# A change to a kernel

A Trainium2 kernel in raw Bass. Each change is traced through the code before it is run; then its result is given, and at the end why.

## The inputs

From the reference program:

~~~python
kernel_name = 'mk_decoder_postln_d1_seqx_r8_56c187'
~~~

The reference program's inputs, by name, type and shape:

~~~text
x: float32 [16, 128, 128]
ctx_1024: float32 [16, 128, 128]
L0_attn_W_Q: float32 [16, 64, 128]
L0_attn_b_Q: float32 [16, 64]
L0_attn_W_K: float32 [16, 64, 128]
L0_attn_b_K: float32 [16, 64]
L0_attn_W_V: float32 [16, 64, 128]
L0_attn_b_V: float32 [16, 64]
L0_attn_W_O: float32 [16, 128, 64]
L0_attn_b_O: float32 [128]
L0_xattn_Wq: float32 [1024, 128]
L0_xattn_bq: float32 [1024]
L0_xattn_Wk: float32 [1024, 128]
L0_xattn_bk: float32 [1024]
L0_xattn_Wv: float32 [1024, 128]
L0_xattn_bv: float32 [1024]
L0_xattn_Wo: float32 [128, 1024]
L0_xattn_bo: float32 [128]
L0_ffn_routing_token: float32 [128]
L0_ffn_light_gamma: float32 [128]
L0_ffn_light_w1: float32 [128, 64]
L0_ffn_light_b1: float32 [64]
L0_ffn_light_w2: float32 [64, 128]
L0_ffn_light_b2: float32 [128]
L0_ffn_heavy_gamma: float32 [128]
L0_ffn_heavy_w1: float32 [128, 512]
L0_ffn_heavy_b1: float32 [512]
L0_ffn_heavy_w2: float32 [512, 128]
L0_ffn_heavy_b2: float32 [128]
~~~

## The kernel

This version passes the check below. Parts that the changes do not touch are left out, as marked.

~~~python
from contextlib import ExitStack
import concourse.bass as bass
from concourse import mybir
B, T, D = 16, 128, 128
H, DH = 16, 64
HD = H * DH
NC = HD // 128
HALF = T // 2
IH, J, K = 2, 4, 8
K2 = 4
FH, FL = 512, 64
NF = FH // 128 + 1
FP = NF * 128
GB = 4
BANK = 512
EPS = 1e-5
NG = B // GB
WARM_PRODUCTS = 12
def build(nc, x_nat, x_t, ctx_t, w_qk, w_v, w_o, b_qk, b_v, b_o,
          w2_q, w2_k, w2_v, w2_o, b2_q, b2_k, b2_v, b2_o,
          w_up, g_light, g_heavy, w_down, b_up, bd_light, bd_heavy,
          ident_in, perm_in, mask_in, own_j_in, out):
    fp32 = mybir.dt.float32
    fp32r = mybir.dt.float32r
    ALU = mybir.AluOpType
    ACT = mybir.ActivationFunctionType
    AX = mybir.AxisListType
    ctx = ExitStack()
    with ctx:
        def sb(name, shape, dtype=fp32):
            return ctx.enter_context(nc.sbuf_tensor(name, shape, dtype))
        def sem(name):
            return ctx.enter_context(nc.semaphore(name))
# ... lines 34 to 61 left out
        xg, xg_hi, xg_lo = sb("xg", [128, GB * T]), sb("xg_hi", [128, GB * T], fp32r), sb("xg_lo", [128, GB * T], fp32r)
        cg, cg_hi, cg_lo = sb("cg", [128, GB * T]), sb("cg_hi", [128, GB * T], fp32r), sb("cg_lo", [128, GB * T], fp32r)
        xres = [sb(f"xres{i}", [T, D]) for i in range(2)]
        qt = sb("qt", [128, NC * GB * T])
# ... lines 66 to 102 left out
        rn = sb("rn", [T, 1])
        xn = sb("xn", [T, D])
        x2b = sb("x2b", [T, B * D])
        xnt = sb("xnt", [128, B * T])
        ht = [[tile[:, c * GB * T:(c + 1) * GB * T] for c in range(first, first + NF)] for tile, first in ((qt, 0), (kt, 1))]
        t3 = kt[:, 0:GB * D]
        st3 = sb("st3", [T, GB * 6])
        mv3 = sb("mv3", [T, GB * 2])
        ve3 = sb("ve3", [T, GB])
        rs3 = sb("rs3", [T, GB])
        wqk, wv, wv2 = pt, x2b, v2
        wup = x2b[:, (B - 5) * D:(B - 5) * D + FP]
        fx_hi, fx_lo = [xg_hi, cg_hi], [xg_lo, cg_lo]
        ps = ctx.enter_context(nc.psum_tensor("ps", [128, 8 * BANK], fp32))
        def bank(n, cols=BANK, banks=1):
            return ps[:, n * BANK:n * BANK + (banks - 1) * BANK + cols]
        T_BANK = [7, 0, 1, 6]
        V_BANK = [7, 0]
        PV_BANK = [1, 6]
        S_BANK = [7, 0, 1, 6]
        V2, O, PT2, PV2, Q2, O2, S2 = [2, 3], 4, 5, [4, 5], [2, 3], 2, 4
        X1T, X2T = 7, 0
        BLOCK_BANKS = {blk: [2, 3, 4, 5] for blk in "ABCDEF"}
        FIRST_BANKS = S_BANK
        def dve_count(group, blk, r):
            return 8 * group + 2 * "ABCD".index(blk) + r + 1
        def act_count(group, blk, r):
            return 8 * group + 2 * "ABCD".index(blk) + r - 1
        def k2_dve_count(group, blk, r):
            if group == 0:
                return 4 * "EF".index(blk) + r + 1
            return 4 * group + 4 + 2 * "EF".index(blk) + r + 1
        def k2_act_count(group, blk, r):
            return 4 * group - 4 + 2 * "EF".index(blk) + r - 1
        def k2_unit(blk, r):
            return 4 * "EF".index(blk) + r
        def pt_part(u):
            half, e = u // 2, u % 2
            return (pt[:, half * 8 * T:(half + 1) * 8 * T].rearrange("p (h e q) -> p e h q", h=8, e=2)[:, e],
                    bank(T_BANK[u]).rearrange("p (h q) -> p h q", h=8))
        def ot2_half(k2):
            return (ot2[:, k2 * K2 * 128:(k2 + 1) * K2 * 128].rearrange("p (k h e) -> p e k h", k=K2, h=H),
                    bank(PV2[k2]).rearrange("p (e k h) -> p e k h", k=K2, h=H))
        H_BANK = [0, 7, 0, 7, 0, 3, 7, 0, 3, 7, 0, 3, 7, 0, 3, 7, 0, 3, 7, 0]
        Y_BANK, LAST_Y_BANK = [1, 6, 1], [6, 2, 4, 5]
# ... lines 148 to 163 left out
        in_mask, in_own_j = sem("in_mask"), sem("in_own_j")
        in_wo2 = sem("in_wo2")
        in_bo2 = sem("in_bo2")
        in_ffn = sem("in_ffn")
# ... lines 168 to 170 left out
        f_hi, f_lo = sem("f_hi"), sem("f_lo")
        mm_qk, mm_v, mm_s, mm_t, mm_pv, mm_o = (sem(n) for n in ("mm_qk", "mm_v", "mm_s", "mm_t", "mm_pv", "mm_o"))
        mm_x1t, mm_k2, mm_q2, mm_v2, mm_s2 = (sem(n) for n in ("mm_x1t", "mm_k2", "mm_q2", "mm_v2", "mm_s2"))
        mm_pt2, mm_pv2, mm_o2, mm_x2t = (sem(n) for n in ("mm_pt2", "mm_pv2", "mm_o2", "mm_x2t"))
        mm_h, mm_y = sem("mm_h"), sem("mm_y")
# ... lines 176 to 181 left out
        q2_ready, v2s_ready, s2_ready = (sem(n) for n in ("q2_ready", "v2s_ready", "s2_ready"))
        mx2_ready, sub2_ready, exp2_ready, sum2_ready, inv2_ready, p2_ready = (
            sem(n) for n in ("mx2_ready", "sub2_ready", "exp2_ready", "sum2_ready", "inv2_ready", "p2_ready"))
        pb_ready, ot2_by_act, ot2_by_dve = sem("pb_ready"), sem("ot2_by_act"), sem("ot2_by_dve")
# ... lines 186 to 194 left out
        FIRST_LOOPED, LAST_LOOPED, LAST = 3, 14, B + 1
        def run_steps(eng, step):
            for s in range(FIRST_LOOPED):
                step(s, s // 2, s // GB, s % GB, s < B, 1 <= s <= B, s >= 2)
            with eng.Fori(0, (LAST_LOOPED + 1 - FIRST_LOOPED) // GB) as i:
                for n in range(FIRST_LOOPED, FIRST_LOOPED + GB):
                    step(GB * i + n, GB // 2 * i + n // 2, i + n // GB, n % GB, True, True, True)
            for s in range(LAST_LOOPED + 1, B):
                step(s, s // 2, s // GB, s % GB, s < B, 1 <= s <= B, s >= 2)
        def s_late(s):
            return not isinstance(s, int) or s > 2
        def looped(s):
            return not isinstance(s, int) or FIRST_LOOPED <= s <= LAST_LOOPED
        QK_PARTS = [slice(0, 256), slice(256, BANK)] + [slice(u * BANK, (u + 1) * BANK) for u in range(1, 4)]
        HALVES = [slice(0, BANK), slice(BANK, 2 * BANK)]
        SPLITS = ([(wqk, wqk_hi, wqk_lo, cols, loaded) for cols, loaded in zip(QK_PARTS, in_wqk)] +
# ... lines 211 to 265 left out
        def _(pool):
# ... lines 267 to 279 left out
            def minus_max2(s):
                pool.wait_ge(mx2_ready, s - 1)
                nc.gpsimd.tensor_tensor(s2v, s2v, mx2[:].unsqueeze(2).to_broadcast([128, IH * K, H]),
                                        ALU.subtract).then_inc(sub2_ready, 1)
            def over_sum2(s):
                pool.wait_ge(inv2_ready, s - 1)
                nc.gpsimd.tensor_tensor(p2[:].rearrange("p (i g) -> p i g", g=H), s2v,
                                        inv2[:].unsqueeze(2).to_broadcast([128, IH * K, H]), ALU.mult).then_inc(p2_ready, 1)
            def rstd2(s):
                pool.wait_ge(mv2_ready, s - 1)
                nc.gpsimd.tensor_tensor(ve2[:], mv2[:, 1:2], eps[:, 0:1], ALU.add).then_inc(ve2_ready, 1)
                pool.wait_ge(ve2_ready, s - 1)
                nc.gpsimd.tensor_tensor(rs2[:], ve2[:], minus_half[:, 0:1], ALU.pow).then_inc(rs2_ready, 1)
            def rstd1(s, b_par):
                pool.wait_ge(mv1_ready, s)
                nc.gpsimd.tensor_tensor(ve1[:], mv1[:, 1:2], eps[:, 0:1], ALU.add).then_inc(ve1_ready, 1)
                pool.wait_ge(ve1_ready, s)
                nc.gpsimd.tensor_tensor(rs1[:], ve1[:], minus_half[:, 0:1], ALU.pow).then_inc(rs1_ready, 1)
            def x1_biased(s, b_par):
                if isinstance(s, int) and s == 1:
                    pool.wait_ge(in_bo2, 16)
                pool.wait_ge(x1_ready, s)
                nc.gpsimd.tensor_tensor(x1b[b_par][:], x1[:], bo2_row[:], ALU.add).then_inc(x1b_ready, 1)
            def rms2(s):
                pool.wait_ge(ssm_ready, s - 1)
                nc.gpsimd.tensor_tensor(rn[:], ssm[:], minus_half[:, 0:1], ALU.pow).then_inc(rn_ready, 1)
                nc.gpsimd.tensor_tensor(x2b[:, bass.ds((s - 2) * D, D)], x2[:], bdl_row[:], ALU.add).then_inc(x2b_ready, 1)
            def over_sum(s, half):
                pool.wait_ge(inv_ready, 2 * s + half + 1)
                ph = p[:, half * 8 * T:(half + 1) * 8 * T].rearrange("q (h k) -> q h k", h=8)
                nc.gpsimd.tensor_tensor(ph, ph, row_inv[:, 8 * half:8 * half + 8].unsqueeze(2).to_broadcast([T, 8, T]),
                                        ALU.mult).then_inc(p_ready, 1)
            def step(s, h, g, phase, a, bc, d):
# ... lines 313 to 333 left out
                if isinstance(s, int) and s == 2:
                    pool.wait_ge(wup_split, 1)
                    nc.gpsimd.tensor_tensor(wup_lo[:], wup, wup_hi[:].bitcast(fp32), ALU.subtract).then_inc(wup_split, 1)
                if isinstance(s, int) and s == 1:
                    pool.wait_ge(in_ffn, 7 * 16)
# ... lines 339 to 349 left out
            def rstd3(n, cols):
                pool.wait_ge(mv3_ready, n + 1)
                nc.gpsimd.tensor_tensor(ve3[:, cols], mv3[:].rearrange("p (b m) -> p b m", m=2)[:, cols, 1], eps[:, cols], ALU.add).then_inc(ve3_ready, 1)
                pool.wait_ge(ve3_ready, n + 1)
                nc.gpsimd.tensor_tensor(rs3[:, cols], ve3[:, cols], minus_half[:, cols], ALU.pow).then_inc(rs3_ready, 1)
# ... lines 355 to 362 left out
        def _(act):
            act.dma_start(bqk[:], b_qk).then_inc(in_bqk, 16)
            act.dma_start(xres[0][:], x_nat[0]).then_inc(in_xres[0], 16)
            def split_hi(n):
                tile, hi, _, cols, loaded = SPLITS[n]
                act.wait_ge(loaded, 16)
                nc.scalar.activation(hi[:, cols], tile[:, cols], ACT.Copy).then_inc(w_hi, 1)
            def x_high(group):
                act.wait_ge(in_xg, 16 * group + 16)
                nc.scalar.activation(xg_hi[:], xg[:], ACT.Copy).then_inc(x_hi, 1)
            def c_high(group):
                act.wait_ge(in_cg, 16 * group + 16)
                nc.scalar.activation(cg_hi[:], cg[:], ACT.Copy).then_inc(c_hi, 1)
            def qk_out(group, blk, banks=None):
                banks = banks or BLOCK_BANKS[blk]
                for r in (2, 3):
                    u = 4 * "ABCD".index(blk) + r
                    dst = (qt if u < NC else kt)[:, (u % NC) * GB * T:(u % NC + 1) * GB * T]
                    act.wait_ge(mm_qk, 16 * group + u + 1)
                    nc.scalar.activation(dst, bank(banks[r]), ACT.Identity, bias=bqk[:, u:u + 1],
                                         scale=DH ** -0.5 if u < NC else 1.0).then_inc(qk_by_act, 1)
            def k2_out(group, blk):
                for r in (2, 3):
                    c = k2_unit(blk, r)
                    act.wait_ge(mm_k2, 8 * group + c + 1)
                    for i in range(2):
                        hd = 2 * c + i
                        dst = kb[:].rearrange("p (t g) -> p t g", g=H)[:, :, hd]
                        last = nc.scalar.activation(dst, bank(BLOCK_BANKS[blk][r])[:, i * 256:(i + 1) * 256], ACT.Identity,
                                                    bias=bk2[:, hd:hd + 1])
                    last.then_inc(k2_by_act, 1)
            def exp2(s):
                act.wait_ge(sub2_ready, s - 1)
                nc.scalar.activation(s2[:], s2[:], ACT.Exp, scale=DH ** -0.5).then_inc(exp2_ready, 1)
            def regrouped(s):
                act.wait_ge(mm_pv2, 2 * (s - 2) + 2)
                dst, src = ot2_half(0)
                nc.scalar.activation(dst, src, ACT.Copy).then_inc(ot2_by_act, 1)
            def normed_x2(s):
                act.wait_ge(rn_ready, s - 1)
                nc.scalar.activation(xn[:], x2[:], ACT.Copy, scale=rn[:, 0:1]).then_inc(xn_ready, 1)
            def x2_transposed(s, where):
                act.wait_ge(mm_x2t, s - 1)
                nc.scalar.activation(xnt[:, bass.ds((s - 2) * T, T)], bank(where, T), ACT.Copy).then_inc(xnt_ready, 1)
            def f_high(g):
                act.wait_ge(xnt_ready, GB * g + GB)
                if g == 0:
                    act.wait_ge(mm_v, 2 * B)
                if g == 1:
                    act.wait_ge(mm_v2, 2 * B)
                if g > 1:
                    act.wait_ge(mm_h, NF * (g - 1))
                nc.scalar.activation(fx_hi[g % 2][:], xnt[:, g * GB * T:(g + 1) * GB * T], ACT.Copy).then_inc(f_hi, 1)
            def gelu(n):
                g, c = n // NF, n % NF
                act.wait_ge(mm_h, n + 1)
                nc.scalar.activation(ht[g % 2][c], bank(H_BANK[n]), ACT.Gelu, bias=bup[:, c:c + 1]).then_inc(ht_ready, 1)
            def step(s, h, g, phase, a, bc, d):
                par, b_par = phase % 2, 1 - phase % 2
                def transposed(u):
                    act.wait_ge(mm_t, 4 * s + u + 1 if u < 2 else 4 * s - 4 + u + 1)
                    dst, src = pt_part(u)
                    nc.scalar.activation(dst, src, ACT.Copy).then_inc(pt_ready, 1)
                def exponentials(q):
                    act.wait_ge(max_ready, 4 * s + q + 1)
                    for pos in range(4):
                        hd = 8 * (q // 2) + 2 * pos + q % 2
                        last = nc.scalar.activation(p[:, hd * T:(hd + 1) * T], bank(S_BANK[q])[:, pos * T:(pos + 1) * T], ACT.Exp,
                                                    bias=neg_max[:, hd:hd + 1], accum_out=row_sum[:, hd:hd + 1])
                    last.then_inc(exp_ready, 1)
                def values_out(s, par):
                    for u in range(2):
                        act.wait_ge(mm_v, 2 * s + u + 1)
                        nc.scalar.activation(v[par][:, u * BANK:(u + 1) * BANK], bank(V_BANK[u]), ACT.Copy).then_inc(v_ready, 1)
                static = isinstance(s, int)
                if static and s == 0:
                    split_hi(0)
                    x_high(0)
                    split_hi(1)
                    split_hi(2)
                    split_hi(3)
                    act.wait_ge(bq_scaled, 1)
                    qk_out(0, "A", FIRST_BANKS)
                    qk_out(0, "B")
                    split_hi(4)
                projecting = phase < 2 and a
                if bc:
                    transposed(2)
                    transposed(3)
                if phase == 0 and a and bc:
                    qk_out(g, "B")
                if phase == 1 and a and not static:
                    k2_out(g, "E")
                if d and projecting:
                    exp2(s)
                if phase == 0 and a:
                    qk_out(g, "C")
                if phase == 0 and a:
                    qk_out(g, "D")
                if static and s == 0:
                    split_hi(5)
                    split_hi(6)
                if phase == 1 and a and not static:
                    k2_out(g, "F")
                if a and bc:
                    values_out(s, par)
                if d and not projecting:
                    exp2(s)
                if a:
# ... lines 472 to 475 left out
                if bc:
                    act.wait_ge(mm_x1t, s)
                    nc.scalar.activation(x1t[:], bank(X1T, T), ACT.Copy).then_inc(x1t_ready, 1)
                if not static or s > 2:
                    x2_transposed(s - 1, X2T)
                if a:
                    exponentials(2)
                if phase == 0 and bc and a:
                    act.wait_ge(mm_v2, 2 * s)
                    c_high(g)
                if phase == 3 and not static:
                    act.wait_ge(mm_v, 2 * s + 2)
                    x_high(g + 1)
                if static and s == B - 1:
                    f_high(0)
                if d:
                    regrouped(s)
                if a:
                    exponentials(3)
                if static and s == 2:
                    act.wait_ge(wup_scaled, 2)
                    nc.scalar.activation(wup_hi[:], wup, ACT.Copy).then_inc(wup_split, 1)
                if static and s == 0:
                    values_out(0, 0)
                    c_high(0)
                    split_hi(7)
                    split_hi(8)
                if a:
                    transposed(0)
                    transposed(1)
                if phase == 3 and not static:
                    qk_out(g + 1, "A")
            run_steps(act, step)
            for u in (2, 3):
                act.wait_ge(mm_t, 4 * (B - 1) + u + 1)
                dst, src = pt_part(u)
                nc.scalar.activation(dst, src, ACT.Copy).then_inc(pt_ready, 1)
            exp2(B)
            act.wait_ge(in_ffn, 7 * 16)
            gelu(0)
            gelu(1)
            f_high(1)
            gelu(2)
            act.wait_ge(mm_x1t, B)
            nc.scalar.activation(x1t[:], bank(X1T_TAIL, T), ACT.Copy).then_inc(x1t_ready, 1)
            normed_x2(B - 1)
            regrouped(B)
            gelu(3)
            x2_transposed(B - 1, X2T_TAIL[0])
            gelu(4)
            f_high(2)
            nc.scalar.activation(spare[:], warm[:, 0:1], ACT.Exp).then_inc(spare_set, 1)
            exp2(LAST)
# ... lines 529 to 538 left out
            x2_transposed(LAST, X2T_TAIL[2])
            f_high(3)
            for n in range(11, NF * NG):
                gelu(n)
        @block.vector
        def _(dve):
            nc.vector.memset(warm[:], 0.0).then_inc(warm_set, 1)
            s2v = s2[:].rearrange("p (i g) -> p i g", g=H)
            def split_lo(n):
                tile, hi, lo, cols, _ = SPLITS[n]
                dve.wait_ge(w_hi, n + 1)
                nc.vector.tensor_tensor(lo[:, cols], tile[:, cols], hi[:, cols].bitcast(fp32), ALU.subtract).then_inc(w_lo, 1)
            def x_low(group):
                dve.wait_ge(x_hi, group + 1)
                nc.vector.tensor_tensor(xg_lo[:], xg[:], xg_hi[:].bitcast(fp32), ALU.subtract).then_inc(x_lo, 1)
            def c_low(group):
                dve.wait_ge(c_hi, group + 1)
                nc.vector.tensor_tensor(cg_lo[:], cg[:], cg_hi[:].bitcast(fp32), ALU.subtract).then_inc(c_lo, 1)
            def qk_out(group, blk, banks=None):
                banks = banks or BLOCK_BANKS[blk]
                for r in (0, 1):
                    u = 4 * "ABCD".index(blk) + r
                    dst = (qt if u < NC else kt)[:, (u % NC) * GB * T:(u % NC + 1) * GB * T]
                    dve.wait_ge(mm_qk, 16 * group + u + 1)
                    nc.vector.tensor_scalar(dst, bank(banks[r]), DH ** -0.5 if u < NC else 1.0, bqk[:, u:u + 1],
                                            ALU.mult, ALU.add).then_inc(qk_by_dve, 1)
            def k2_out(group, blk, units=(0, 1)):
                for r in units:
                    c = k2_unit(blk, r)
                    dve.wait_ge(mm_k2, 8 * group + c + 1)
                    dst = kb[:].rearrange("p (t g) -> p t g", g=H)[:, :, 2 * c:2 * c + 2]
                    nc.vector.tensor_tensor(dst, bank(BLOCK_BANKS[blk][r]).rearrange("p (i t) -> p t i", i=2),
                                            bk2[:, 2 * c:2 * c + 2].unsqueeze(1).to_broadcast([128, GB * HALF, 2]),
                                            ALU.add).then_inc(k2_by_dve, 1)
            def regrouped(s):
                dve.wait_ge(mm_pv2, 2 * (s - 2) + 2)
                dst, src = ot2_half(1)
                nc.vector.tensor_copy(dst, src).then_inc(ot2_by_dve, 1)
            def max2(s):
                dve.wait_ge(s2_ready, s - 1)
                nc.vector.reduce_max(mx2[:], s2v, AX.X).then_inc(mx2_ready, 1)
            def sums2(s):
                dve.wait_ge(exp2_ready, s - 1)
                nc.vector.reduce_sum(sum2[:], s2v, AX.X).then_inc(sum2_ready, 1)
            def inverse_sums2(s):
                dve.wait_ge(sum2_ready, s - 1)
                nc.vector.reciprocal(inv2[:], sum2[:]).then_inc(inv2_ready, 1)
            def block_diagonal(s, ih):
                dve.wait_ge(mm_pt2, s - 1)
                o = pb[:, ih * 512:(ih + 1) * 512].rearrange("p (q k h) -> p q k h", q=2 * J, k=K2)
                i = bank(PT2)[:, ih * 128:(ih + 1) * 128].rearrange("p (q h) -> p q h", h=H)
                nc.vector.tensor_tensor(o, i.unsqueeze(2).to_broadcast([128, 2 * J, K2, H]),
                                        mask[:].unsqueeze(1).unsqueeze(3).to_broadcast([128, 2 * J, K2, H]),
                                        ALU.mult).then_inc(pb_ready, 1)
            def stats2(s, par):
                dve.wait_ge(mm_o2, s - 1)
                dve.wait_ge(x1b_ready, s - 1)
                nc.vector.tensor_tensor(t2[:], bank(O2, D), x1b[par][:], ALU.add).then_inc(sum2x_ready, 1)
                dve.wait_ge(sum2x_ready, s - 1)
                nc.vector.bn_stats(st2[:], t2[:]).then_inc(stats2_ready, 1)
                dve.wait_ge(bq_scaled, 1)
                dve.wait_ge(stats2_ready, s - 1)
                nc.vector.bn_aggr(mv2[:], st2[:]).then_inc(mv2_ready, 1)
            def x2_out(s):
                if not (isinstance(s, int) and s == 2):
                    dve.wait_ge(x2b_ready, s - 2)
                    dve.wait_ge(xn_ready, s - 2)
                dve.wait_ge(rs2_ready, s - 1)
                nc.vector.tensor_scalar(x2[:], t2[:], mv2[:, 0:1], rs2[:, 0:1], ALU.subtract, ALU.mult).then_inc(x2_ready, 1)
                dve.wait_ge(x2_ready, s - 1)
                nc.vector.tensor_tensor_reduce(out=sq[:], in0=x2[:], in1=x2[:], scale=1.0, scalar=0.0,
                                               op0=ALU.mult, op1=ALU.add, accum_out=ss[:, 0:1]).then_inc(ss_ready, 1)
                dve.wait_ge(ss_ready, s - 1)
                nc.vector.tensor_scalar(ssm[:], ss[:], 1e-24, None, ALU.max).then_inc(ssm_ready, 1)
            def f_low(g):
                dve.wait_ge(f_hi, g + 1)
                nc.vector.tensor_tensor(fx_lo[g % 2][:], xnt[:, g * GB * T:(g + 1) * GB * T],
                                        fx_hi[g % 2][:].bitcast(fp32), ALU.subtract).then_inc(f_lo, 1)
            def attention_out(s, u):
                dve.wait_ge(mm_pv, 2 * s - 2 + u + 1)
                nc.vector.tensor_tensor(ot[:, u * BANK:(u + 1) * BANK].rearrange("p (c t) -> p c t", c=4),
                                        bank(PV_BANK[u]).rearrange("p (c t) -> p c t", c=4),
                                        bv[:, 4 * u:4 * u + 4].unsqueeze(2).to_broadcast([128, 4, T]),
                                        ALU.add).then_inc(ot_ready, 1)
            def values2_out(s, u, d):
                if u == 0 and d:
                    dve.wait_ge(v2_moved, 16 * 16 * (s - 1))
                dve.wait_ge(mm_v2, 2 * s - 2 + u + 1)
                nc.vector.tensor_tensor(v2s[:, u * BANK:(u + 1) * BANK], bank(V2[u]),
                                        bv2_row[:, u * BANK:(u + 1) * BANK], ALU.add).then_inc(v2s_ready, 1)
            def stats1(s, b_par):
                dve.wait_ge(mm_o, s)
                dve.wait_ge(xres_ready, s)
                nc.vector.tensor_tensor(t1[:], bank(O, D), xres[b_par][:], ALU.add).then_inc(sum1_ready, 1)
                dve.wait_ge(sum1_ready, s)
                nc.vector.bn_stats(st1[:], t1[:]).then_inc(stats1_ready, 1)
                dve.wait_ge(bq_scaled, 1)
                dve.wait_ge(stats1_ready, s)
                nc.vector.bn_aggr(mv1[:], st1[:]).then_inc(mv1_ready, 1)
            def x1_out(s):
                dve.wait_ge(rs1_ready, s)
                nc.vector.tensor_scalar(x1[:], t1[:], mv1[:, 0:1], rs1[:, 0:1], ALU.subtract, ALU.mult).then_inc(x1_ready, 1)
            def q2_out(s, u):
                dve.wait_ge(mm_q2, 2 * s - 2 + u + 1)
                heads = slice(8 * u, 8 * u + 8)
                nc.vector.tensor_tensor(qt2[:].rearrange("p (t h) -> p t h", h=H)[:, :, heads],
                                        bank(Q2[u]).rearrange("p (h t) -> p t h", h=8),
                                        bq2[:, heads].unsqueeze(1).to_broadcast([128, HALF, 8]), ALU.add).then_inc(q2_ready, 1)
            def pick_own(s):
                dve.wait_ge(mm_s2, s)
                scores = bank(S2, BANK, 2).rearrange("p (i j g) -> p i j g", i=IH * K, j=J)
                own = s2v
                nc.vector.tensor_scalar(own, scores[:, :, 0], own_j[:, 0:1], None, ALU.mult).then_inc(own_picked, 1)
                for j in range(1, J):
                    dve.wait_ge(own_picked, (J - 1) * s - (J - 1) + j)
                    nc.vector.scalar_tensor_tensor(out=own, in0=scores[:, :, j], scalar=own_j[:, j:j + 1], in1=own,
                                                   op0=ALU.mult, op1=ALU.add).then_inc(own_picked if j < J - 1 else s2_ready, 1)
            def step(s, h, g, phase, a, bc, d):
                par, b_par = phase % 2, 1 - phase % 2
                static = isinstance(s, int)
                def score_max(q):
                    first = 8 * (q // 2) + q % 2
                    dve.wait_ge(mm_s, 4 * s + q + 1)
                    nc.vector.reduce_max(neg_max[:, first:first + 7:2], bank(S_BANK[q]).rearrange("p (h k) -> p h k", h=4),
                                         AX.X, negate=True).then_inc(max_ready, 1)
                def inverse_sums(half):
                    heads = slice(8 * half, 8 * half + 8)
                    dve.wait_ge(exp_ready, 4 * s + 2 * half + 2)
                    nc.vector.reciprocal(row_inv[:, heads], row_sum[:, heads]).then_inc(inv_ready, 1)
                if static and s == 0:
                    split_lo(0)
                    dve.wait_ge(in_bqk, 16)
                    nc.vector.tensor_scalar(bqk[:, 0:NC], bqk[:, 0:NC], DH ** -0.5, None, ALU.mult).then_inc(bq_scaled, 1)
                    x_low(0)
                    dve.wait_ge(bq_scaled, 1)
                    split_lo(1)
                    split_lo(2)
                    split_lo(3)
                    qk_out(0, "A", FIRST_BANKS)
                    qk_out(0, "B")
                    split_lo(4)
                if phase == 0 and a:
                    qk_out(g, "C")
                projecting = phase < 2 and a
                if d and projecting:
                    sums2(s)
                    inverse_sums2(s)
                if phase == 0 and a:
                    qk_out(g, "D")
                if phase == 1 and a and not static:
                    k2_out(g, "F")
                if bc:
                    if static and s == 1:
                        dve.wait_ge(in_bv, 16)
                    for u in range(2):
                        attention_out(s, u)
                        if d and not projecting:
                            (sums2, inverse_sums2)[u](s)
                if a:
                    score_max(0)
                    score_max(1)
                if not static or s > 2:
                    x2_out(s - 1)
                if bc:
# ... lines 703 to 715 left out
                if static and s == 0:
# ... lines 717 to 730 left out
                    return
                if a and not (static and s == 1):
                    score_max(2)
                if bc:
                    if static and s == 1:
                        dve.wait_ge(in_bv2, 16)
                    values2_out(s, 0, d)
                if a:
                    score_max(3)
                if bc:
                    values2_out(s, 1, d)
                if phase == 3 and not static:
                    x_low(g + 1)
                if static and s == B - 1:
                    f_low(0)
                if bc:
                    if static and s == 1:
                        dve.wait_ge(in_own_j, 16)
                    queries_first = phase == 3 and not (static and s == B - 1)
                    if d and not queries_first:
                        regrouped(s)
                    q2_out(s, 0)
                    if static and s == 1:
                        inverse_sums(1)
                    q2_out(s, 1)
                    if d and queries_first:
                        regrouped(s)
                if phase == 0 and a and bc:
                    c_low(g)
                if phase == 3 and not static:
                    qk_out(g + 1, "A")
                if a and not (static and s == 1):
                    inverse_sums(1)
                if d:
# ... lines 765 to 768 left out
                if phase == 0 and a:
                    k2_out(g, "E")
                if phase == 3 and not static:
                    qk_out(g + 1, "B")
                if static and s == 1:
# ... lines 774 to 778 left out
            def y_out(g):
                dve.wait_ge(x2b_ready, GB * (g + 1))
                dve.wait_ge(mm_y, g + 1)
                if g:
                    dve.wait_ge(out_ready, g)
                nc.vector.tensor_tensor(t3, bank(Y_BANK[g]), x2b[:, g * (GB * D):(g + 1) * (GB * D)], ALU.add).then_inc(y_read, 1)
            def stats3(g):
                dve.wait_ge(y_read, g + 1)
                for bb in range(GB):
                    last = nc.vector.bn_stats(st3[:, 6 * bb:6 * bb + 6], t3v[:, bb, :])
                last.then_inc(stats3_ready, 1)
                dve.wait_ge(stats3_ready, g + 1)
                for bb in range(GB):
                    last = nc.vector.bn_aggr(mv3[:, 2 * bb:2 * bb + 2], st3[:, 6 * bb:6 * bb + 6])
                last.then_inc(mv3_ready, 1)
            def scale3(g):
                dve.wait_ge(rs3_ready, g + 1)
                for bb in range(GB):
                    col = (g * GB + bb) * D
                    last = nc.vector.tensor_scalar(x2b[:, col:col + D], t3v[:, bb, :], mv3[:, 2 * bb:2 * bb + 1],
                                                   rs3[:, bb:bb + 1], ALU.subtract, ALU.mult)
                last.then_inc(out_ready, 1)
            def sum3_of_batch(bb):
                n = NG - 1 + bb
                col = (B - GB + bb) * D
                if bb == 0:
                    dve.wait_ge(x2b_ready, B)
                    dve.wait_ge(out_ready, NG - 1)
                dve.wait_ge(mm_y, n + 1)
                nc.vector.tensor_tensor(t3v[:, bb, :], bank(LAST_Y_BANK[bb], D), x2b[:, col:col + D], ALU.add).then_inc(y_read, 1)
                dve.wait_ge(y_read, n + 1)
                nc.vector.bn_stats(st3[:, 6 * bb:6 * bb + 6], t3v[:, bb, :]).then_inc(stats3_ready, 1)
                dve.wait_ge(stats3_ready, n + 1)
                nc.vector.bn_aggr(mv3[:, 2 * bb:2 * bb + 2], st3[:, 6 * bb:6 * bb + 6]).then_inc(mv3_ready, 1)
            def scale3_of_batch(bb):
                col = (B - GB + bb) * D
                dve.wait_ge(rs3_ready, NG - 1 + bb + 1)
                nc.vector.tensor_scalar(x2b[:, col:col + D], t3v[:, bb, :], mv3[:, 2 * bb:2 * bb + 1],
                                        rs3[:, bb:bb + 1], ALU.subtract, ALU.mult).then_inc(out_ready, 1)
            attention_out(B, 0)
            sums2(B)
# ... lines 820 to 861 left out
        def _(pe):
# ... lines 863 to 865 left out
            def product3(out_cols, w_hi_cols, w_lo_cols, m_hi, m_lo):
                nc.tensor.matmul(out_cols, w_hi_cols, m_hi, start=True, stop=False)
                nc.tensor.matmul(out_cols, w_hi_cols, m_lo, start=False, stop=False)
                return nc.tensor.matmul(out_cols, w_lo_cols, m_hi, start=False, stop=True)
            def project_qk(group, blk, before, banks=None, units=range(4)):
                for r in units:
                    u = 4 * "ABCD".index(blk) + r
                    before(r)
                    cols = slice(u * 128, (u + 1) * 128)
                    product3(bank((banks or BLOCK_BANKS[blk])[r]), wqk_hi[:, cols], wqk_lo[:, cols], xg_hi[:], xg_lo[:]).then_inc(mm_qk, 1)
            def project_k2(group, blk, before, units=range(4)):
                for r in units:
                    c = k2_unit(blk, r)
                    before(r)
                    for i in range(2):
                        hd = 2 * c + i
                        for ih in range(IH):
                            own = cg[:].rearrange("p (b e t) -> p b e t", b=GB, e=IH)[:, :, ih, :]
                            last = nc.tensor.matmul(bank(BLOCK_BANKS[blk][r])[64 * ih:64 * ih + 64, i * 256:(i + 1) * 256],
                                                    wk2[:, hd * DH:(hd + 1) * DH], own, start=True, stop=True)
                    last.then_inc(mm_k2, 1)
            def transpose_p2(s):
                pe.wait_ge(p2_ready, s - 1)
                for ih in range(IH):
                    last = nc.tensor.transpose(bank(PT2)[:, ih * 128:(ih + 1) * 128], p2[:, ih * 128:(ih + 1) * 128], ident[:])
                last.then_inc(mm_pt2, 1)
            def weighted_v2(s, ih, src=v2):
                pe.wait_ge(pb_ready, 2 * (s - 2) + 2)
                for n in range(2 * J):
                    j, pp = n // 2, n % 2
                    q = pp * J + j
                    e = ih * J + j
                    for k2 in range(2):
                        rows = slice(64 * k2, 64 * k2 + 64)
                        last = nc.tensor.matmul(bank(PV2[k2])[64 * pp:64 * pp + 64, e * 64:(e + 1) * 64],
                                                src[rows, (q * IH + ih) * DH:(q * IH + ih + 1) * DH],
                                                pb[rows, (ih * 2 * J + q) * 64:(ih * 2 * J + q + 1) * 64], start=True, stop=True)
                last.then_inc(mm_pv2, 1)
            def project_o2(s):
                pe.wait_ge(ot2_by_act, s - 1)
                pe.wait_ge(ot2_by_dve, s - 1)
                for k in range(K):
                    last = nc.tensor.matmul(bank(O2, D), ot2[:, k * 128:(k + 1) * 128], wo2[:, k * D:(k + 1) * D],
                                            start=k == 0, stop=k == K - 1)
                last.then_inc(mm_o2, 1)
            def transpose_x2(s, where):
                pe.wait_ge(xn_ready, s - 1)
                nc.tensor.transpose(bank(where, T), xn[:], ident[:]).then_inc(mm_x2t, 1)
            def up(n):
                g, c = n // NF, n % NF
                cols = slice(c * 128, (c + 1) * 128)
                if c == 0:
                    pe.wait_ge(f_lo, g + 1)
                before = [k for k in range(n) if H_BANK[k] == H_BANK[n]]
                if before:
                    pe.wait_ge(ht_ready, before[-1] + 1)
                product3(bank(H_BANK[n]), wup_hi[:, cols], wup_lo[:, cols],
                         fx_hi[g % 2][:], fx_lo[g % 2][:]).then_inc(mm_h, 1)
            def down(n):
                g, c = n // NF, n % NF
                pe.wait_ge(ht_ready, n + 1)
                if c == 0 and g > 1:
                    pe.wait_ge(y_read, g - 1)
                for bb in range(GB):
                    last = nc.tensor.matmul(bank(Y_BANK[g])[:, bb * D:(bb + 1) * D], ht[g % 2][c][:, bb * T:(bb + 1) * T],
                                            wdn[:, c * D:(c + 1) * D],
                                            start=c == 0 and bb == 0, stop=c == NF - 1, skip_group_check=True)
                if c == NF - 1:
                    last.then_inc(mm_y, 1)
            def down_batch(bb):
                g = NG - 1
                for c in range(NF):
                    if bb == 0:
                        pe.wait_ge(ht_ready, NF * g + c + 1)
                    last = nc.tensor.matmul(bank(LAST_Y_BANK[bb], D), ht[g % 2][c][:, bb * T:(bb + 1) * T], wdn[:, c * D:(c + 1) * D],
                                            start=c == 0, stop=c == NF - 1)
                last.then_inc(mm_y, 1)
            def transpose_p(n, half):
                pe.wait_ge(p_ready, 2 * n + half + 1)
                for i in range(8):
                    hd = 8 * half + i
                    for e in range(2):
                        rows = slice(HALF * e, HALF * e + HALF)
                        mm = nc.tensor.transpose(bank(T_BANK[2 * half + e])[:, i * HALF:(i + 1) * HALF],
                                                 p[rows, hd * T:(hd + 1) * T], ident[rows, rows])
                        if i == 7:
                            mm.then_inc(mm_t, 1)
            def project_q2(s, u):
                pe.wait_ge(v2s_ready, 2 * s - 2 + u + 1)
                for i in range(8):
                    hd = 8 * u + i
                    for ih in range(IH):
                        last = nc.tensor.matmul(bank(Q2[u])[64 * ih:64 * ih + 64, i * HALF:(i + 1) * HALF],
                                                wq2[:, hd * DH:(hd + 1) * DH], x1t[:, ih * HALF:(ih + 1) * HALF], start=True, stop=True)
                last.then_inc(mm_q2, 1)
            def weighted(s, b_par):
                for u in range(2):
                    pe.wait_ge(pt_ready, 4 * s - 4 + u + 3)
                    if u == 0:
                        pe.wait_ge(v_ready, 2 * s)
                    for i in range(8):
                        hd = 8 * u + i
                        last = nc.tensor.matmul(bank(PV_BANK[u])[64 * (i % 2):64 * (i % 2) + 64, (i // 2) * T:(i // 2 + 1) * T],
                                                v[b_par][:, hd * DH:(hd + 1) * DH], pt[:, hd * T:(hd + 1) * T], start=True, stop=True)
                    last.then_inc(mm_pv, 1)
            def values(phase):
                own = slice(phase * T, (phase + 1) * T)
                for u in range(2):
                    cols = slice(u * BANK, (u + 1) * BANK)
                    nc.tensor.matmul(bank(V_BANK[u]), xg_lo[:, own], wv_hi[:, cols], start=True, stop=False)
                    nc.tensor.matmul(bank(V_BANK[u]), xg_hi[:, own], wv_hi[:, cols], start=False, stop=False)
                    nc.tensor.matmul(bank(V_BANK[u]), xg_hi[:, own], wv_lo[:, cols], start=False, stop=True).then_inc(mm_v, 1)
            def values2(u, own):
                cols = slice(u * BANK, (u + 1) * BANK)
                nc.tensor.matmul(bank(V2[u]), cg_lo[:, own], wv2_hi[:, cols], start=True, stop=False)
                nc.tensor.matmul(bank(V2[u]), cg_hi[:, own], wv2_hi[:, cols], start=False, stop=False)
                nc.tensor.matmul(bank(V2[u]), cg_hi[:, own], wv2_lo[:, cols], start=False, stop=True).then_inc(mm_v2, 1)
            def project_o():
                for c in range(NC):
                    last = nc.tensor.matmul(bank(O, D), ot[:, c * T:(c + 1) * T], wo[:, c * D:(c + 1) * D],
                                            start=c == 0, stop=c == NC - 1)
                last.then_inc(mm_o, 1)
            def scores2(phase):
                for i in range(K * 2):
                    k, pp = i // 2, i % 2
                    first = ((phase - 1) % GB * K * 2 + i) * J * H
                    for ih in range(IH):
                        rows = slice(64 * ih, 64 * ih + 64)
                        last = nc.tensor.matmul(bank(S2 + ih)[64 * pp:64 * pp + 64, k * 64:(k + 1) * 64],
                                                qt2[rows, i * J * H:(i + 1) * J * H], kb[rows, first:first + J * H], start=True, stop=True)
                last.then_inc(mm_s2, 1)
            def step(s, h, g, phase, a, bc, d):
# ... lines 998 to 1000 left out
                def read(r, before):
                    group, blk = before
                    if r < 2:
                        pe.wait_ge(qk_by_dve, dve_count(group, blk, r))
                    else:
                        pe.wait_ge(qk_by_act, act_count(group, blk, r))
                def read_k2(r, blk):
                    if r < 2 or g == 0:
                        pe.wait_ge(k2_by_dve, k2_dve_count(g, blk, r))
                    else:
                        pe.wait_ge(k2_by_act, k2_act_count(g, blk, r))
                def ring_wait(r):
                    if phase == 0 and a:
                        read(r, (g, "D"))
                    elif phase == 1 and a:
                        read_k2(r, "F")
                    elif r == 0 and late:
                        pe.wait_ge(sum2x_ready, s - 2)
                    elif r == 2:
                        pe.wait_ge(s2_ready, s - 1)
                def scores(half):
                    for i in range(8):
                        hd = 8 * half + i
                        rows = slice(64 * (i % 2), 64 * (i % 2) + 64)
                        cols = slice(((hd // 2) * GB + phase) * T, ((hd // 2) * GB + phase + 1) * T)
                        for qh in range(2):
                            first = cols.start + qh * HALF
                            mm = nc.tensor.matmul(bank(S_BANK[2 * half + i % 2])[qh * HALF:(qh + 1) * HALF, (i // 2) * T:(i // 2 + 1) * T],
                                                  qt[rows, first:first + HALF], kt[rows, cols], start=True, stop=True)
                        if i >= 6:
                            mm.then_inc(mm_s, 1)
                if static and s == 0:
# ... lines 1033 to 1037 left out
                    pe.wait_ge(x_lo, 1)
                    nc.tensor.matmul(bank(FIRST_BANKS[0]), wqk_hi[:, 0:128], xg_lo[:], start=False, stop=True).then_inc(mm_qk, 1)
                    project_qk(0, "A", lambda r: None, FIRST_BANKS, units=(1,))
                    pe.wait_ge(w_hi, 2)
                    nc.tensor.matmul(bank(FIRST_BANKS[2]), wqk_hi[:, 256:384], xg_hi[:], start=True, stop=False)
                    nc.tensor.matmul(bank(FIRST_BANKS[2]), wqk_hi[:, 256:384], xg_lo[:], start=False, stop=False)
                    pe.wait_ge(w_lo, WQK_SPLIT[0])
                    nc.tensor.matmul(bank(FIRST_BANKS[2]), wqk_lo[:, 256:384], xg_hi[:], start=False, stop=True).then_inc(mm_qk, 1)
                    project_qk(0, "A", lambda r: None, FIRST_BANKS, units=(3,))
                    pe.wait_ge(w_lo, WQK_SPLIT[1])
# ... lines 1048 to 1132 left out
                    pe.wait_ge(v_ready, 2)
                if a:
                    if late:
                        pe.wait_ge(xnt_ready, s - 2)
                    transpose_p(s, 0)
                if static and s == 0:
                    project_k2(0, "F", lambda r: read_k2(r, "E"), units=(2, 3))
                if phase == 3 and not static:
                    pe.wait_ge(x_lo, g + 2)
                    bank_read = [(q2_ready, 2 * s - 1), (q2_ready, 2 * s), (ot2_by_act, s - 1), (ot2_by_dve, s - 1)]
                    project_qk(g + 1, "A", lambda r: pe.wait_ge(*bank_read[r]))
                    read(0, (g + 1, "A"))
                if d:
                    if static and s == 2:
                        pe.wait_ge(in_wo2, 16)
                    pe.wait_ge(q2_ready, 2 * s - 1)
                    project_o2(s)
                if phase == 3 and not static:
                    read(2, (g + 1, "A"))
                    read(3, (g + 1, "A"))
                if bc:
                    pe.wait_ge(q2_ready, 2 * s)
                    if phase == 1:
                        read_k2(1, "F")
                        read_k2(3, "F")
                    scores2(phase)
                if phase == 3 and not static:
                    project_qk(g + 1, "B", lambda r: pe.wait_ge(sum2x_ready, s - 1) if r == 0 else read(1, (g + 1, "A")),
                               units=(0, 1))
                if phase == 0 and a and s > 0:
                    pe.wait_ge(in_cg, 16 * g + 16)
                    project_k2(g, "E", lambda r: pe.wait_ge(sum2x_ready, s - 1) if r == 0 else None, units=(0, 1))
            for s in range(B):
                step(s, s // 2, s // GB, s % GB, s < B, 1 <= s <= B, s >= 2)
            transpose_p(B - 1, 1)
            pe.wait_ge(wup_split, 2)
            pe.wait_ge(pt_ready, 4 * B - 2)
            up(0)
            up(1)
            weighted(B, 1)
            pe.wait_ge(sum2x_ready, B - 2)
            for u in range(2):
                values2(u, slice((GB - 1) * T, GB * T))
            pe.wait_ge(s2_ready, B - 1)
            pe.wait_ge(ot_ready, 2 * B)
            project_o()
            transpose_p2(B)
            down(0)
            up(2)
            down(1)
            pe.wait_ge(v2s_ready, 2 * B - 1)
            pe.wait_ge(x1_ready, B)
            nc.tensor.transpose(bank(X1T_TAIL, T), x1[:], perm[:]).then_inc(mm_x1t, 1)
            pe.wait_ge(v2_moved, 16 * 16 * (B - 1))
            pe.wait_ge(sum1_ready, B)
            weighted_v2(B, 0)
            weighted_v2(B, 1)
            pe.wait_ge(x1t_ready, B)
            project_q2(B, 0)
            project_q2(B, 1)
            up(3)
            pe.wait_ge(q2_ready, 2 * B)
            pe.wait_ge(ot2_by_act, B - 1)
            pe.wait_ge(ot2_by_dve, B - 1)
            scores2(0)
            up(4)
            transpose_x2(B - 1, X2T_TAIL[0])
            project_o2(B)
            down(2)
            down(3)
            pe.wait_ge(xnt_ready, B - 2)
            up(5)
            down(4)
            transpose_p2(LAST)
            up(6)
            up(7)
            pe.wait_ge(v2_moved, 16 * 16 * B)
            weighted_v2(LAST, 0, v2_last)
            weighted_v2(LAST, 1, v2_last)
            pe.wait_ge(sum2x_ready, B - 1)
            transpose_x2(B, X2T_TAIL[1])
            down(5)
            down(6)
            pe.wait_ge(xnt_ready, B - 1)
            project_o2(LAST)
            up(8)
            down(7)
            up(9)
            down(8)
            up(10)
            down(9)
            up(11)
            transpose_x2(LAST, X2T_TAIL[2])
            for n in range(10, 15):
                down(n)
                up(n + 2)
            for n in range(17, NF * NG):
                up(n)
            for bb in range(GB):
# ... lines 1232 to 1234 left out
def kernel(x, ctx_1024, L0_attn_W_Q, L0_attn_b_Q, L0_attn_W_K, L0_attn_b_K, L0_attn_W_V, L0_attn_b_V, L0_attn_W_O,
# ... lines 1236 to 1241 left out
    def a(z):
        return np.ascontiguousarray(np.asarray(z))
    def chunks(z):
        return a(np.asarray(z).reshape(-1, 128).T)
    def twice(z):
        z = np.asarray(z).reshape(H, DH).T
        return a(np.concatenate([z, z], 0))
# ... lines 1249 to 1256 left out
    c = np.asarray(ctx_1024)
    b_up = np.zeros((128, NF), np.float32)
    b_up[:, 0:NF - 1] = np.asarray(L0_ffn_heavy_b1).reshape(NF - 1, 128).T
    b_up[0:FL, NF - 1] = np.asarray(L0_ffn_light_b1)
    w_up = np.zeros((D, FP), np.float32)
    w_up[:, 0:FH] = np.asarray(L0_ffn_heavy_w1)
    w_up[:, FH:FH + FL] = np.asarray(L0_ffn_light_w1)
    w_down = np.zeros((NF, 128, D), np.float32)
    w_down[0:NF - 1] = np.asarray(L0_ffn_heavy_w2).reshape(NF - 1, 128, D)
    w_down[NF - 1, 0:FL] = np.asarray(L0_ffn_light_w2)
    arrays = {
# ... lines 1268 to 1297 left out
    args = {n: nc.dram_tensor(n, z.shape, mybir.dt.from_np(z.dtype), kind="ExternalInput").ap() for n, z in arrays.items()}
    out = nc.dram_tensor("out", (B, T, D), mybir.dt.float32, kind="ExternalOutput").ap()
# ... lines 1300 to 1303 left out
~~~

## The check

Each version is built for the chip and then run in the instruction-level simulator with its race detector on. The run must end, and the outputs must be finite and agree with the reference within bounds. A version can fail by a data race, a semaphore race, a deadlock, NaN or inf, wrong values, a read of memory that it has not written, or a refusal by the build. The simulator fills memory that was never written with NaN and refuses most reads of bytes that still belong to an earlier tile.

## Change 1, to the kernel above

~~~diff
--- before.py
+++ after.py
@@ -746,7 +746,7 @@
                 if bc:
                     if static and s == 1:
                         dve.wait_ge(in_own_j, 16)
-                    queries_first = phase == 3 and not (static and s == B - 1)
+                    queries_first = phase > 0
                     if d and not queries_first:
                         regrouped(s)
                     q2_out(s, 0)
@@ -1142,9 +1142,8 @@
                     bank_read = [(q2_ready, 2 * s - 1), (q2_ready, 2 * s), (ot2_by_act, s - 1), (ot2_by_dve, s - 1)]
                     project_qk(g + 1, "A", lambda r: pe.wait_ge(*bank_read[r]))
                     read(0, (g + 1, "A"))
-                if d:
-                    if static and s == 2:
-                        pe.wait_ge(in_wo2, 16)
+                scores_first = phase in (1, 2) or s == B - 1
+                if d and not scores_first:
                     pe.wait_ge(q2_ready, 2 * s - 1)
                     project_o2(s)
                 if phase == 3 and not static:
@@ -1156,6 +1155,11 @@
                         read_k2(1, "F")
                         read_k2(3, "F")
                     scores2(phase)
+                if d and scores_first:
+                    if static and s == 2:
+                        pe.wait_ge(in_wo2, 16)
+                    pe.wait_ge(q2_ready, 2 * s - 1)
+                    project_o2(s)
                 if phase == 3 and not static:
                     project_qk(g + 1, "B", lambda r: pe.wait_ge(sum2x_ready, s - 1) if r == 0 else read(1, (g + 1, "A")),
                                units=(0, 1))
~~~

### Trace

1. Hunks in order.
   - DVE step: `queries_first` becomes `phase > 0`. `regrouped(s)` (reads bank PV2[1]=5, writes half of `ot2`, increments `ot2_by_dve`) moves behind both `q2_out` calls for phases 1 and 2 and for s=15. It was already there for phase 3 with s<15.
   - PE step, first part: the early `project_o2(s)` now runs only when `d and not scores_first`, with `scores_first = phase in (1, 2) or s == B - 1`. The `in_wo2` wait leaves this place.
   - PE step, second part: for `scores_first` steps, `project_o2(s)` (reads `ot2` and `wo2`, writes bank O2=2, increments `mm_o2`) follows `scores2(phase)`, carrying the `in_wo2` and `q2_ready` waits. `scores2` writes banks S2+ih = 4 and 5.

2. Is the `in_wo2` wait still met before the first read of `wo2`? The first step with d is s=2, phase 2, where `scores_first` is true. The wait `pe.wait_ge(in_wo2, 16)` stands in the late block before `project_o2(2)`. No earlier `project_o2` exists, so the load is covered.

3. Is bank 2 safe for the late `project_o2`? Q2[0] is bank 2 and O2 is bank 2. The late block waits `q2_ready >= 2*s - 1`, and PE has already waited `q2_ready, 2 * s` under `if bc:`. For s=2 the values are 3 and 4. Both `q2_out` reads of banks 2 and 3 are complete, so this place closes.

4. Can the new order stall? At s=2, DVE runs `q2_out(2,0)`, `q2_out(2,1)`, then `regrouped(2)`, which waits `mm_pv2 >= 2`. The in-step call of `weighted_v2` is in lines left out. Its result was already needed by `project_o2` at the earlier place, through `ot2_by_dve`, so it is issued before that point. Neither `q2_out` nor `scores2` waits on `mm_o2` in printed lines. PE issues both `scores2` and `project_o2` without waiting for `pick_own` or `stats2` in between, so either DVE order of those is served. Nothing printed forms a cycle.

5. What protected banks 4 and 5 against `scores2`? `weighted_v2` leaves its output in PV2 = [4, 5]. ACT `regrouped` reads bank 4 through `ot2_half(0)`, and DVE `regrouped` reads bank 5 through `ot2_half(1)`. Before the change every d step called `project_o2` ahead of `scores2`. Its first lines are `pe.wait_ge(ot2_by_act, s - 1)` and `pe.wait_ge(ot2_by_dve, s - 1)`. Those waits were the printed guard for overwriting banks 4 and 5, and they have moved behind `scores2`.

6. Does another wait replace them at s=2? PE goes from `transpose_p(2, 0)` to `pe.wait_ge(q2_ready, 4)`. The phase 1 waits do not apply, and `scores2` contains no wait. `q2_ready` reaches 4 when `q2_out(2, 1)` completes. In the new DVE order `regrouped(2)` comes only after that instruction. PE may therefore write bank 5 with ih=1, in all partitions through pp=0 and 1, while DVE starts `tensor_copy(dst, src)` from bank 5. No printed semaphore puts the read before the write.

7. Does ACT have an order for bank 4? ACT's `regrouped(2)` follows `exponentials(2)` and signals only `ot2_by_act`. `q2_ready` is raised by DVE and says nothing of that ACT read. The following `exponentials(3)` would raise `exp_ready`, but no printed PE wait in this stretch uses it. Bank 4 is exposed as well.

8. A middle trip, s=5, phase 1: the extra waits are `read_k2(1, "F")` and `read_k2(3, "F")`. The DVE `k2_out(g, "F")` comes before `regrouped(5)`, and ACT's F block comes before its own `regrouped(5)`. Those counts cannot cover the reads. The trip s=6 repeats s=2. At s=15, `queries_first` is now true and `scores_first` is true, while phase 3's `bank_read` waits belong to the branch not taken at s=15 if `static` holds there. That definition is left out and is not needed for the finding.

9. Phase 0 steps (4, 8, 12) and phase 3 steps below 15 keep `project_o2` before `scores2`, so their guard stands. The tail also has explicit `ot2_by_act` and `ot2_by_dve` waits at B-1 before `scores2(0)`. That matches the need found in step 5.

10. The Trainium skill's PSUM page states that a TensorE write and a VectorE or ScalarE read on the same bank and quadrant need a semaphore between them and otherwise raise a collision. Here even the data dependence is lost: the scores can replace the weighted values before they are copied. Lines 1048 to 1132 are left out, and a wait there is not assumed. The forecast is an unordered PE write against the DVE read of bank 5 and the ACT read of bank 4, first at s=2. Wrong values could follow from it, but the race detector should meet the unordered pair first.

Verdict before the run: it fails with a data race (chance of passing: 4 in 100).

### Result

The version failed with a data race.

~~~text
PsumBankConflict: PSUM bank conflict (core 0): PE WRITE(ps) and the earlier Activation READ(ps) both use PSUM bank 4, partitions 0-31, and nothing orders them: the earlier instruction is Activation instruction #83 and engine PE is only synchronized with Activation instructions through #78.
Prior Instruction I-767 : ACT Activation wait:S[mm_pv2]>=2 out=[dt.float32@ot_set:[[1024, 128], [1, 8], [8, 64]]] in=[dt.float32@ps_set+2048:[[4096, 128], [1, 512]], 0, 1, 0] func=ActivationFunctionType.Copy  update:S[ot2_by_act]++1
Current Instruction I-2730 :  PE Matmult wait:S[q2_ready]>=4 out=[dt.float32@ps_set+2048:[[4096, 64], [1, 64]]] in=[dt.float32@kb_set+1024:[[4096, 64], [1, 64]], dt.float32@qt2_set:[[1024, 64], [1, 64]]] start_tensor_calc=True stop_tensor_calc=True tile_size=(64, 64) tile_position=(0, 0) 
~~~

## Trying a fix

Steps 5 and 7 found this: Matmult I-2730 overwrites bank 4 after only q2_ready>=4, while Activation #83 reads it and PE knows Activation only through #78. A repair must restore both ot2 waits directly before scores2(phase), covering step 6's bank 5 too and keeping the new order.

~~~diff
--- before.py
+++ after.py
@@ -1155,4 +1155,7 @@
                         read_k2(1, "F")
                         read_k2(3, "F")
+                    if d and scores_first:
+                        pe.wait_ge(ot2_by_act, s - 1)
+                        pe.wait_ge(ot2_by_dve, s - 1)
                     scores2(phase)
                 if d and scores_first:
~~~

The two counts put both regrouped reads before any scores2 write, at every moved step including s=15. The DVE copy needs only mm_pv2, raised earlier on PE, so no printed cycle arises. Bank 2 stays guarded by q2_ready before project_o2 and by sum2x_ready afterwards. The remaining risk lies in left-out lines, such as the order of stats2 and pick_own, and looks small. Chance of passing: 93 in 100.

The patched version passed the check.

The run confirms that the two waits order both copies before `scores2`; it was not on a chip, and the bank 5 wait was not tested alone. The patch cures the fault; `scores2` again follows both copies, as it did before the change. "The DVE copy needs only mm_pv2" is incomplete: it also stands behind `q2_out`, which waits `mm_q2`. "Raised earlier on PE" rests on left-out lines, and so do the calls of `ring_wait`, which holds some of the `sum2x_ready` waits. Moving `project_o2` back before `scores2` would also restore the order, though no run shows it.

## Why change 1 failed

The deciding rule comes from the message and from the Trainium skill's PSUM page: a TensorE write and a ScalarE read of one bank and quadrant must be ordered. Before the change, the two `ot2` waits inside `project_o2(s)` gave that order. By that page a run on a chip would be harmed if the two overlap: the colliding read mostly returns wrong data, and the run ends with status 1004. Even without overlap, an early PE write would replace the weighted values.

The trace in hindsight. The forecast was right. Steps 5 to 7 decided it, and they hold; step 7 names the reported pair. Step 4 inferred the place of the in-step `weighted_v2`, whose call is left out, from the wait in `project_o2`, and the patched version, which keeps the moved calls and ran to its end, bears out that the order does not stall. Step 8 left the definition of `static` open. Step 10 assumed no hidden wait; the result settles that for bank 4. Its "otherwise raise a collision" says too much: only accesses that overlap in time collide. The bank 5 race of step 6 was not reported, and no run shows it alone; the patched version waits `ot2_by_dve` before `scores2` as well.

To carry over. When a call is moved past another on one engine, list the waits inside it and check which memory, here PSUM banks, the overtaking call touches; a semaphore raised by the Vector engine covers an Activation read only if a chain of waits leads from that read to the increment.
